# A change to a kernel

A Trainium2 kernel in raw Bass. Each change is traced through the code before it is run; then its result is given, and at the end why.

## The inputs

From the reference program:

~~~python
kernel_name = 'mk_conv_attn_hybrid_d2_conv_nchw256_r4_57004c'
~~~

The reference program's inputs, by name, type and shape:

~~~text
x: float32 [8, 64, 56, 56]
L0_conv_weight: float32 [64, 576]
L1_attn_Wq: float32 [64, 64]
L1_attn_bq: float32 [64]
L1_attn_Wk: float32 [64, 64]
L1_attn_bk: float32 [64]
L1_attn_Wv: float32 [64, 64]
L1_attn_bv: float32 [64]
L1_ffn_gate_w: float32 [64, 16]
L1_ffn_gate_b: float32 [16]
L1_ffn_w1: float32 [16, 64, 128]
L1_ffn_w2: float32 [16, 64, 128]
L1_ffn_w3: float32 [16, 128, 64]
~~~

## The kernel

This version passes the check below. Parts that the changes do not touch are left out, as marked.

~~~python
import concourse.bass as bass
from concourse import mybir
from contextlib import ExitStack
f32 = mybir.dt.float32
f32r = mybir.dt.float32r
i32 = mybir.dt.int32
u32 = mybir.dt.uint32
ALU = mybir.AluOpType
ACT = mybir.ActivationFunctionType
AX = mybir.AxisListType
BATCHES, CHANNELS, SIDE = 8, 64, 56
TOKENS = SIDE * SIDE
ROWS = 8
CHUNK = ROWS * SIDE
CHUNKS = TOKENS // CHUNK
ALL = BATCHES * CHUNKS
TILE = 112
PER = CHUNK // TILE
TILES = TOKENS // TILE
PAD = SIDE + 2
TAPS = 9
KERNEL = 3
EXPERTS, HIDDEN, TOP = 16, 128, 2
SLOTS = 128
SORTED_MOST = TOP * TOKENS // SLOTS + EXPERTS - 1
SLICE = -(-SORTED_MOST // CHUNKS)
PAIRS = SLICE // 2
SORTED_TILES = SLICE * CHUNKS
DIGIT = EXPERTS.bit_length() - 1
LAST_PAIRS = -(-(SORTED_MOST - SLICE * (CHUNKS - 1)) // 2)
ALL_PAIRS = PAIRS * (CHUNKS - 1) + LAST_PAIRS
FX_PARTS = ((0, 3), (3, PAIRS))
OCOLS = CHANNELS + 1
GN_EPS, LN_EPS = 1e-5, 1e-5
ONE = 1
ROWS_MOVED = 16 * TOP * PER
assert SLICE % 2 == 0 and TOKENS % CHUNK == 0 and 0 < LAST_PAIRS <= FX_PARTS[0][1]
# ... lines 38 to 44 stand in the diff
LAST = LATE + 2 * CHUNKS - 1
STEPS = [(0, "pre", "normed"), (1, "pre", "conv"), (2, "pre", "convolved"), (3, "pre", "tokens"),
         (4, "post", "attended"), (4, "post", "residual"), (6, "post", "norm2a"), (7, "post", "norm2b"), (8, "post", "apply2"),
         (9, "stats", "stats"), (10, "post", "turned2"), (10, "pre", "norm1a"), (11, "post", "gate"), (11, "pre", "norm1b"),
         (12, "post", "logits"), (13, "stats", "mean"), (13, "stats", "deviation"), (14, "stats", "variance"), (14, "stats", "scale"),
         (14, "pre", "apply1"), (15, "post", "picked"), (16, "pre", "turned"), (16, "post", "compared"), (16, "post", "gate_exp"),
# ... lines 51 to 57 stand in the diff
MAXIMA = (1, 2, 2, 2) + 15 * (1,) + (2, 2, 2)
MAXIMA_ROUTING = (2, 2, 2, 2, 1, 2, 1, 1, 1, 2, 1, 1, 1, 2) + 7 * (1,)
MAX_TO = 22
GROUP = 4
Z_AFTER = 2
PROBS = 7
KEY_TILES = -(-TOKENS // 128)
GIVING = TILES - KEY_TILES
OWN = PER - GIVING
GIVEN = 128 - TILE
FILLED = GIVING * TILE // GIVEN
LAST_GROUP = KEY_TILES // GROUP * GROUP - GROUP
assert sum(MAXIMA) == TILES and sum(MAXIMA_ROUTING) == TILES
assert 0 < GIVING < PER and FILLED <= KEY_TILES - OWN
SHIFT = 23
def wait_apart(engine, sem, value):
    engine.wait_ge(sem, value)
    engine.nop(nofuse=True)
def moved(count, parity):
    return (count + 1 - parity) // 2 * ROWS_MOVED
class Link:
    def __init__(self, engine, sem, start):
        self.engine, self.sem, self.start, self.count = engine, sem, start, 0
    def __call__(self, instruction, apart=False):
        instruction.then_inc(self.sem, 1)
        self.count += 1
        (wait_apart if apart else type(self.engine).wait_ge)(self.engine, self.sem, ONE + self.start + self.count)
class At:
    def __init__(self, u, c):
        self.u, self.c, self.static = u, c, isinstance(c, int)
        self.n = CHUNKS * u + c
        self.attends = 0 <= u < BATCHES
        self.ahead = self.attends and not (u == BATCHES - 1 and self.static and c == CHUNKS - 1)
        self.asks = self.attends and self.n + 2 < ALL
        self.ask_at = 18 if c else 17
        self.next_u = u + 1 if self.static and c == CHUNKS - 1 else u
        self.next_c = 0 if self.static and c == CHUNKS - 1 else c + 1
    def index(self, stage):
        return min(max(self.n - LAG[stage], 0), ALL)
    def active(self, stage):
        if stage == "stats":
            return 0 <= self.u + 2 < BATCHES
        return 0 <= self.n - LAG[stage] < ALL
    def scatters(self):
        return [CHUNKS * (self.u - 1) + c for c in SCATTERS[self.c]] if 0 <= self.u - 1 < BATCHES else []
# ... lines 103 to 111 stand in the diff
        out = [("scatter", m, j) for m in self.scatters() for j in range(PER)]
        back = [("gather", k, j) for _, k in At(*divmod(self.n + 1, CHUNKS)).combines() for j in range(PER)]
        return out + back if self.c else back + out
    def stores(self):
        if self.attends:
            return [self] if self.active("experts") else []
        if self.n >= ALL + LAG["experts"]:
            return []
        turn = ALL + LAG["experts"] - CHUNKS
        ends = self.n in (turn - 1, ALL + LAG["experts"] - 1)
        first = self.n if self.n in (ALL, turn) else self.n - 1
        return [At(*divmod(n, CHUNKS)) for n in range(first, self.n + ends) if ALL <= n < ALL + LAG["experts"]]
    def combined_before(self):
        return sum(len(At(*divmod(n, CHUNKS)).combines()) for n in range(self.n))
    def batch(self, stage):
        return (self.n - LAG[stage]) // CHUNKS
    def pair_count(self):
        return LAST_PAIRS if self.static and self.chunk("experts") == CHUNKS - 1 else PAIRS
    def pairs_before(self):
        index = self.index("experts")
        return index // CHUNKS * ALL_PAIRS + index % CHUNKS * PAIRS
    def chunk(self, stage):
        return self.index(stage) - CHUNKS * self.batch(stage)
def alone_pairs(at):
    turn = ALL + LAG["experts"] - CHUNKS
    bodies = range(ALL, turn) if at.n < turn else range(turn, ALL + LAG["experts"])
    return [(mine, pair) for mine in (At(*divmod(n, CHUNKS)) for n in bodies) for pair in range(mine.pair_count())]
def expert_steps(at):
    if at.attends:
# ... lines 141 to 145 left out
    here = [k for k, (mine, _) in enumerate(pairs) if mine.n == at.n]
    if here[-1] == len(pairs) - 1:
        here += [len(pairs) + k for k in range(3)]
    for place, k in enumerate(here):
        for name, behind in (("fx", 0), ("hidden", 1), ("gated", 1), ("down", 3), ("turn", 2)):
            if 0 <= k - behind < len(pairs):
                steps.append((at.steps() - KEY_TILES + 1 + 4 * place, name) + pairs[k - behind])
# ... lines 153 to 159 left out
def build(nc, x, conv_w, wq, bq, wk, bk, wv, bv, gate_w, gate_b, w1, w2, w3, out):
    def scratch(name, shape):
        return nc.dram_tensor(name, shape, f32, kind="Internal").ap()
    sorted_x = [scratch(f"sorted_x{p}", (2 * ALL_PAIRS * SLOTS, 2 * CHANNELS)) for p in range(2)]
    sorted_y = [scratch(f"sorted_y{p}", (2 * ALL_PAIRS * SLOTS, CHANNELS)) for p in range(2)]
    kept = scratch("kept", (ALL, TILE, PER * CHANNELS))
# ... lines 166 to 168 left out
    with ctx:
# ... lines 170 to 175 left out
        before = sb("before", [TILE, TILE])
# ... lines 177 to 212 left out
        k_a = [sb(f"k_a{p}", [128, KEY_TILES * 128], f32r) for p in range(2)]
        v_s = [sb(f"v_s{p}", [128, KEY_TILES, CHANNELS]) for p in range(2)]
# ... lines 215 to 243 left out
        digits = sb("digits", [TILE, CHUNKS, SLICE])
        code_f = sb("code_f", [TILE, CHUNKS, 2])
        codes = sb("codes", [TILE, 4, CHUNKS, 2], i32)
        slot_f = sb("slot_f", [TILE, TOP, TILES])
        slot = sb("slot", [TILE, 4, TOP, TILES], u32)
        fx = sb("fx", [SLOTS, SLICE, 2, CHANNELS])
        fxT = sb("fxT", [128, 2 * SLOTS], f32r)
        th = sb("th", [SLOTS, 2, HIDDEN])
        up = sb("up", [SLOTS, 2, HIDDEN])
        hid = sb("hid", [SLOTS, 2, HIDDEN])
        hidT = sb("hidT", [HIDDEN, 2 * SLOTS])
        fy = [sb(f"fy{p}", [SLOTS, SLICE, CHANNELS]) for p in range(2)]
        spare = (w3s[:].rearrange("p e c -> p (e c)"),
                 fx[:].rearrange("p t a c -> p (t a c)"))
        first_image = [at[:, half * CHUNK:(half + 1) * CHUNK] for at in spare for half in range(2)] + [z_s[:], xn2T[:], x_st[:]]
        got = [[sb(f"got{p}_{m}", [TILE, PER, CHANNELS]) for m in range(TOP)] for p in range(2)]
        tc = [sb(f"tc{p}", [TILE, PER, CHANNELS]) for p in range(2)]
        t_out = sb("t_out", [TILE, PER, 128])
        out_s = sb("out_s", [CHANNELS, CHUNK])
        ps_s = [pb(f"ps_s{i}", [128, 512]) for i in range(2)]
        ps_m = [pb(f"ps_m{i}", [128, 512]) for i in range(2)]
        ps_o = pb("ps_o", [128, 512])
# ... lines 266 to 271 stand in the diff
            gn_var_ready gn_rstd_ready gn_scale_ready xh_in xg_ready border_ready
            conv_done xconv_ready tt_done tok_ready ln_link ln_rstd xn_link xn_ready given xt_done
            q_done q_ready k_ready
            qa_ready max_done max_red maxneg_ready shiftT_done shift_ready s_done p_ready pv_done
            z_ready outp_done o_link o_used t_out_dma
            ln2_link r_rstd xn2_link r_xn_ready r_t_done r_t_ready logit_done r_link gates_link logit_used gate_d_ready gate_e_ready
            gate_ready picks_ready total_done total_ready rank_done rank_ready rt_link slots_ready experts_ready
            zeroed scattered0 scattered1 fx_a_in fx_b_in fx_t_done fxT_ready h_done th_ready f_link hid_ready ht_done
            ht_ready y_done fy_ready fy_out0 fy_out1 gathered0 gathered1 tc_in0 tc_in1 c_link c_ready c_t_done out_ready
            stored""".split()
        s = {n: ctx.enter_context(nc.semaphore(n)) for n in names}
        block = ctx.enter_context(nc.Block())
        def cols(c):
            return bass.ds(c * CHUNK, CHUNK)
        def tiles(c):
            return bass.ds(c * PER, PER)
        def tokens_of(n):
            return slice(n % TOKS * PER, (n % TOKS + 1) * PER)
        def key_tiles(p):
            return k_a[p][:].rearrange("p (t k) -> p t k", k=128)
        def keys_of(p, c):
# ... lines 293 to 296 left out
            return [(0, own, k[:, KEY_TILES - OWN:KEY_TILES, 0:TILE]), (own, CHUNK, k[:, 0:FILLED, TILE:128])]
# ... lines 298 to 304 left out
        def _(sp):
# ... lines 306 to 312 left out
            for m, w in enumerate((wq, wk, wv)):
# ... lines 314 to 320 left out
            def load_halo(b, c, count):
                wait_apart(sp, s["xconv_ready"], ONE + count)
                for half in range(2):
                    rows = halo(At(b - 1, c), half)
                    first = c * ROWS - 1 + half + rows.start
                    sp.dma_start(xh[64 * half:64 * half + 64, rows, :].rearrange("p h w -> p (h w)"),
                                 x_v[b, :, bass.ds(first * SIDE, (rows.stop - rows.start) * SIDE)])\
# ... lines 328 to 331 left out
            def load_slice(at, part):
# ... lines 333 to 336 left out
                first, last = FX_PARTS[part]
                if active and first < count:
# ... lines 339 to 341 left out
                    if at.active("experts"):
                        wait_apart(sp, s["fx_t_done"], ONE + at.pairs_before() + min(last, at.pair_count()))
                    last = min(last, count)
                    sp.dma_start(fx[:, 2 * first:2 * last, :, :].rearrange("p t a c -> p t (a c)"),
                                 sorted_x[b % 2][bass.ds((c * SLICE + 2 * first) * SLOTS, 2 * (last - first) * SLOTS)]
                                 .rearrange("(t p) c -> p t c", p=SLOTS)).then_inc((s["fx_a_in"], s["fx_b_in"])[part], 16)
# ... lines 348 to 353 left out
            def load_expert_weights(pair):
                wait_apart(sp, s["w12_ready"], ONE + pair)
                for half in range(2):
                    for m, w in enumerate((w1, w2)):
                        sp.dma_start((th, up)[m][64 * half:64 * half + 64],
                                     w[bass.ds(pair * 2, 2)].rearrange("e c h -> c e h")).then_inc(s["w12_in"], 16)
            def give(at):
                wait_apart(sp, s["xn_ready"], ONE + at.index("pre") + 1)
                for q in range(TILE // GIVEN):
                    sp.dma_start(v_s[at.batch("pre") % 2][TILE:128, q:FILLED:TILE // GIVEN, :],
                                 v_give[q * GIVEN:(q + 1) * GIVEN, :, :]).then_inc(s["given"], 16)
            def store_experts(at):
                for mine in at.stores():
                    e, b, many = mine.index("experts"), mine.batch("experts"), 2 * mine.pair_count()
                    wait_apart(sp, s["fy_ready"], ONE + mine.pairs_before() + mine.pair_count())
# ... lines 369 to 371 left out
                    sp.dma_start(sorted_y[b % 2][bass.ds(mine.chunk("experts") * (SLICE * SLOTS), many * SLOTS)]
                                 .rearrange("(t p) c -> p t c", p=SLOTS), fy[e % 2][:, 0:many, :]).then_inc(s[f"fy_out{e % 2}"], 16)
            def store_out(k):
                wait_apart(sp, s["out_ready"], ONE + k + 1)
                sp.dma_start(out_v[k // CHUNKS, :, cols(k % CHUNKS)], out_s[:]).then_inc(s["stored"], 16)
            def body(at, following=None):
                if at.active("stats"):
                    load_stats(at)
                for _, k in at.combines():
                    if k >= LATE_CHUNK + 2:
                        continue
                    if k >= 1:
                        wait_apart(sp, s["c_ready"], ONE + k - 1)
                    sp.dma_start(tc[k % 2][:].rearrange("p a c -> p (a c)"),
                                 kept[bass.ds(k, 1)].rearrange("a p c -> (a p) c")).then_inc(s[f"tc_in{k % 2}"], 16)
                if at.active("post"):
                    r = at.index("post")
                    wait_apart(sp, s["o_used"], ONE + r + 1)
                    sp.dma_start(kept[bass.ds(r, 1)].rearrange("a p c -> (a p) c"),
                                 t_now[:].rearrange("p a c -> p (a c)")).then_inc(s["t_out_dma"], 16)
                if at.active("pre") and following is not None:
                    b, c = following
                    load_halo(b, c, at.index("pre") + 1)
                if at.active("pre") and at.c == CHUNKS - 1:
                    give(at)
                if 0 <= at.n < EXPERTS // 2:
                    load_expert_weights(at.n)
                if not at.attends:
                    store_experts(at)
                load_slice(at, 0)
                for place, k in at.combines():
                    if place == 0:
                        store_out(k)
                load_slice(at, 1)
                for place, k in at.combines():
                    if place == 1:
                        store_out(k)
                if at.attends:
                    store_experts(at)
            load_halo(0, 0, 0)
            sp.wait_ge(s["stats_done"], ONE + CHUNKS)
            sp.dma_start(w3s[:], w3.rearrange("e h c -> h e c")).then_inc(s["w3_in"], 16)
            load_stats(LEADS[0])
            for at, nxt in zip(LEADS, LEADS[1:] + [At(0, 0)]):
                load_halo(nxt.u + 1, nxt.c, at.index("pre") + 1)
                if nxt.u < 0:
                    load_stats(nxt)
            give(LEADS[-1])
            for n in range(LAST + 1):
                at, nxt = [At(*divmod(m, CHUNKS)) for m in (n, n + 1)]
                body(at, (nxt.u + 1, nxt.c) if nxt.u + 1 < BATCHES else None)
            sp.wait_ge(s["stored"], ONE + 16 * ALL)
        @block.gpsimd
        def _(pool):
            g = nc.gpsimd
            for n in names:
                if n not in ("zeroed", "scattered0", "scattered1", "gathered0", "gathered1"):
                    g.sem_inc(s[n], 1)
            g.sem_inc(started, 1)
            pool.wait_ge(started, 1)
# ... lines 432 to 445 left out
            for first, last in FX_PARTS:
                for j in range(2 * (last - first)):
                    chain(g.memset(digit[:, 2 * first + j:2 * first + j + 1], float(EXPERTS ** j)))
            chain(g.iota(expert_i[:], pattern=[[1, EXPERTS]], base=0, channel_multiplier=0))
            chain(g.iota(tile_i[:], pattern=[[SLOTS, SORTED_TILES]], base=0, channel_multiplier=0))
# ... lines 451 to 455 left out
            for p in range(2):
                chain(g.memset(v_s[p][96:128, :, :], 0.0))
                chain(g.memset(v_s[p][0:TILE, :, 0:1], 1.0))
                chain(g.memset(key_tiles(p)[:, FILLED:KEY_TILES, TILE:128].bitcast(f32), 0.0))
# ... lines 460 to 469 left out
            def zero(p, c):
                many = min(SLICE, 2 * ALL_PAIRS - c * SLICE)
                for half in range(2):
                    g.dma_start(sorted_x[p][c * SLICE * SLOTS:(c * SLICE + many) * SLOTS, half * CHANNELS:(half + 1) * CHANNELS]
                                .rearrange("(t p) c -> p t c", p=SLOTS), fy[0][:, 0:many, :])\
                        .then_inc(s["zeroed"], 16)
            def scatter(m, j):
# ... lines 477 to 479 left out
                for k in range(TOP):
                    g.indirect_dma_start(
                        out=sorted_x[b % 2], out_offset=bass.IndirectOffsetOnAxis(ap=slot[:, b % 4, k, c * PER + j:c * PER + j + 1], axis=0),
# ... lines 483 to 491 left out
            def gather(k, j):
# ... lines 493 to 496 left out
                for m in range(TOP):
                    g.indirect_dma_start(
                        out=got[k % 2][m][:, j, :], out_offset=None, in_=sorted_y[b % 2],
                        in_offset=bass.IndirectOffsetOnAxis(ap=slot[:, b % 4, m, tile:tile + 1], axis=0)).then_inc(s[f"gathered{k % 2}"], 16)
# ... lines 501 to 506 left out
            def norm1(at):
                wait_apart(pool, s["ln_link"], ONE + (at.index("pre") + 1) * 6)
# ... lines 509 to 515 left out
            def body(at):
# ... lines 517 to 521 left out
                if later == 0 and at.active("pre"):
                    norm1(at)
                for place, (kind, chunk, j) in enumerate(at.moves()):
                    if later and place == later and at.active("pre"):
                        norm1(at)
                    if place % ROW == 0 and at.attends:
                        wait_apart(pool, s["s_done"], ONE + at.n * KEY_TILES + ROWS_AT[place // ROW])
# ... lines 529 to 543 left out
        def _(act):
            a = nc.scalar
            act.wait_ge(started, 1)
            def normed(at):
                n = at.index("pre")
                act.wait_ge(s["gn_scale_ready"], ONE + at.batch("pre") + 1)
# ... lines 550 to 557 left out
            def tokens(at):
                n = at.index("pre")
# ... lines 560 to 562 left out
                a.activation(tok[:, tokens_of(n), :].rearrange("p (h j) c -> p h j c", h=2),
                             ps_y[0:TILE, 0:PER * CHANNELS].rearrange("p (j h c) -> p h j c", j=2, h=2), ACT.Copy)\
                    .then_inc(s["tok_ready"], 1)
            def turned(at):
                n = at.index("pre")
                act.wait_ge(s["xt_done"], ONE + n + 1)
                for first, last, to in keys_of(at.batch("pre") % 2, at.c):
                    done = a.activation(to, ps_y[:, first:last].rearrange("p (t k) -> p t k", k=to.shape[2]), ACT.Copy)
                done.then_inc(s["k_ready"], 1)
            def turned2(at):
# ... lines 573 to 575 left out
                a.activation(xn2T[:], ps_y[:, 0:CHUNK], ACT.Copy).then_inc(s["r_t_ready"], 1)
# ... lines 577 to 581 left out
            def combined(k):
                act.wait_ge(s["c_t_done"], ONE + k + 1)
                act.wait_ge(s["stored"], ONE + k * 16)
                a.activation(out_s[:], ps_y[0:CHANNELS, 0:CHUNK], ACT.Copy).then_inc(s["out_ready"], 1)
                if k >= LATE_CHUNK:
                    wait_apart(act, s["out_ready"], ONE + k + 1)
                    act.dma_start(out_v[k // CHUNKS, :, cols(k % CHUNKS)], out_s[:]).then_inc(s["stored"], 16)
                    if k + 2 < ALL:
                        wait_apart(act, s["c_ready"], ONE + k + 1)
                        act.dma_start(tc[k % 2][:].rearrange("p a c -> p (a c)"),
                                      kept[bass.ds(k + 2, 1)].rearrange("a p c -> (a p) c")).then_inc(s[f"tc_in{k % 2}"], 16)
            def expert(at, name, pair):
                f = at.pairs_before() + pair
                if name == "fx":
                    act.wait_ge(s["fx_t_done"], ONE + f + 1)
                    act.wait_ge(s["h_done"], ONE + f)
                    a.activation(fxT[:], ps_z[:, 0:2 * SLOTS], ACT.Copy).then_inc(s["fxT_ready"], 1)
                elif name == "hidden":
                    act.wait_ge(s["h_done"], ONE + f + 1)
                    act.wait_ge(s["hid_ready"], ONE + f)
                    a.activation(th[:], (ps_x if at.attends else ps_s[f % 2])[:].rearrange("p (t m h) -> p t m h", t=2, m=2)[:, :, 0, :],
                                 ACT.Tanh, scale=0.5).then_inc(s["th_ready"], 1)
# ... lines 604 to 616 stand in the diff
            def next_queries(n):
                act.wait_ge(s["q_done"], ONE + n + 1)
                a.activation(q_a[:, bass.ds(n % QUERIES, 1), :].rearrange("p a c -> p (a c)"), ps_y[:, 0:CHUNK], ACT.Copy)\
                    .then_inc(s["qa_ready"], 1)
            def next_shift(n):
                wait_apart(act, s["shiftT_done"], ONE + n + 1)
                a.activation(q_a[0:1, bass.ds(n % QUERIES, 1), :].rearrange("p a c -> p (a c)"), ps_y[0:1, 0:CHUNK], ACT.Copy)\
                    .then_inc(s["shift_ready"], 1)
            def body(at):
                experts = expert_steps(at)
                for i in range(at.steps()):
                    if at.attends:
                        act.wait_ge(s["s_done"], ONE + at.n * KEY_TILES + (i + 1))
                        a.activation(prob[(at.n * KEY_TILES + i) % PROBS][:], ps_s[(at.n * KEY_TILES + i) % 2][:, 0:CHUNK], ACT.Exp).then_inc(s["p_ready"], 1)
                    if i == Z_AFTER and at.active("post"):
                        act.wait_ge(s["pv_done"], ONE + (at.index("post") + 1) * KEY_TILES)
                        act.wait_ge(s["outp_done"], ONE + at.index("post"))
                        a.activation(z_s[:], ps_o[:, 0:CHUNK], ACT.Copy).then_inc(s["z_ready"], 1)
                    for step, stage, name in STEPS:
# ... lines 636 to 642 stand in the diff
                            expert(mine, name, pair)
                    if i == at.ask_at and at.asks:
                        next_queries(at.n + 2)
                    if i == SHIFT and at.ahead:
                        next_shift(at.n + 1)
            for place in range(CHUNKS + 1):
                if place < CHUNKS:
                    normed(LEADS[place])
                if place >= 1:
                    turned(LEADS[place - 1])
                if place < CHUNKS:
                    tokens(LEADS[place])
                if place in (1, 2):
                    next_queries(place - 1)
            next_shift(0)
            iterations(body)
        @block.vector
        def _(dve):
            v = nc.vector
            dve.wait_ge(started, 1)
            def last_of_image(event):
                return lambda at: event(at.u + 2) if at.static and at.c == CHUNKS - 1 else None
            def expert_weights(pair):
                dve.wait_ge(s["w12_in"], ONE + (pair + 1) * 4 * 16)
                for m, raw in enumerate((th, up)):
# ... lines 668 to 710 left out
            def border(at):
                n = at.index("pre")
# ... lines 713 to 716 left out
            def conv(at):
                n = at.index("pre")
                dve.wait_ge(s["conv_done"], ONE + n + 1)
                dve.wait_ge(s["tt_done"], ONE + n)
                v.tensor_tensor(x_conv[:], ps_z[:, 0:CHUNK // 2], x_now[:], ALU.add)\
                    .then_inc(s["xconv_ready"], 1)
            def norm1a(at):
                n = at.index("pre")
                dve.wait_ge(s["tok_ready"], ONE + n + 1)
                centre(Link(dve, s["ln_link"], n * 6), tok[:, tokens_of(n), :], ln_c, ln_s)
            def norm1b(at):
                spread(Link(dve, s["ln_link"], at.index("pre") * 6 + 3), ln_c, ln_s)
            def apply1(at):
                n, p = at.index("pre"), at.batch("pre") % 2
# ... lines 731 to 734 left out
                else:
                    parts = [(slice(0, OWN), v_s[p][0:TILE, KEY_TILES - OWN:KEY_TILES, KEYS]),
                             (slice(OWN, PER), v_give[:, :, KEYS])]
                    dve.wait_ge(s["given"], ONE + at.batch("pre") * (TILE // GIVEN) * 16)
# ... lines 739 to 755 left out
            def reduces(n, which):
                for m in which:
                    dve.wait_ge(s["max_done"], ONE + n * TILES + (m + 1))
                    v.tensor_reduce(max_part[:, m % PER, m // PER:m // PER + 1],
                                    ps_m[m % 2][0:TILE, 0:CHUNK], AX.X, ALU.max).then_inc(s["max_red"], 1)
# ... lines 761 to 811 left out
            def compared(at):
                here, link = tiles(at.chunk("post")), Link(dve, s["r_link"], at.index("post") * 4 + 2)
                link(v.tensor_copy(top_f[:], top8_i[:, :, 0:TOP]))
                for m, pick in enumerate((pick1, pick2)):
# ... lines 816 to 835 left out
            def route_rank(b, link):
                link(v.tensor_tensor_scan(flat3(upto), not_first[:], flat3(in_tile), 0.0, ALU.mult, ALU.add))
                link(v.tensor_scalar(total_i[:], upto[:, :, TILES - 1], float(SLOTS - 1), None, ALU.add))
# ... lines 839 to 842 left out
            def route_runs(b, link):
                shift = SLOTS.bit_length() - 1
# ... lines 845 to 853 left out
            def route_slots(b, link):
                v.tensor_copy(slot[:, b % 4, :, :], slot_f[:]).then_inc(s["slots_ready"], 1)
                dve.wait_ge(s["slots_ready"], ONE + b + 1)
            def route_experts(b, link, part):
# ... lines 858 to 863 left out
                if part == 4:
# ... lines 865 to 867 left out
                    for m, (first, last) in enumerate(FX_PARTS):
                        one = v.tensor_reduce(code_f[:, :, m], digits[:, :, 2 * first:2 * last], AX.X, ALU.add)
                    link(one)
                    v.tensor_copy(codes[:, b % 4, :, :], code_f[:]).then_inc(s["experts_ready"], 1)
            def expert(at, name, pair):
                f = at.pairs_before() + pair
                if name == "gated":
                    dve.wait_ge(s["th_ready"], ONE + f + 1)
                    both = (ps_x if at.attends else ps_s[f % 2])[:].rearrange("p (t m h) -> p t m h", t=2, m=2)
# ... lines 877 to 880 left out
                    v.tensor_tensor(hid[:], up[:], both[:, :, 1, :], ALU.mult).then_inc(s["hid_ready"], 1)
            def combine(k):
# ... lines 883 to 886 left out
                first, second = got[k % 2]
# ... lines 888 to 891 left out
                link(v.tensor_tensor(first[:], first[:], second[:], ALU.add))
                dve.wait_ge(s["c_t_done"], ONE + k)
                v.tensor_tensor(t_out[:, :, 0:CHANNELS], tc[k % 2][:], first[:], ALU.add).then_inc(s["c_ready"], 1)
            events = {"normed": border, "convolved": conv, "norm1a": norm1a, "norm1b": norm1b,
                      "apply1": apply1, "residual": attended, "norm2a": norm2a, "norm2b": norm2b, "apply2": apply2,
                      "logits": logits, "picked": picked, "compared": compared,
                      "gates": gates_of,
                      "stats": stats, "deviation": last_of_image(deviation), "scale": last_of_image(scale)}
            def body(at):
                routes = at.c == 0 and at.active("post")
                b = at.batch("post")
                codes_at = {4: 0, 5: 1, 9: 2, 13: 3, 17: 4} if at.c == 3 and 0 <= at.u - 1 < BATCHES else {}
                done = 0
                codes_link = Link(dve, s["rt_link"], (at.u - 1) * 25 + 12)
                link = Link(dve, s["rt_link"], b * 25)
                experts = expert_steps(at)
                for i in range(at.steps()):
                    if at.ahead:
                        reach = max_reach(at, i)
                        reduces(at.n + 1, range(done, reach))
                        done = reach
                    for step, stage, name in STEPS:
# ... lines 914 to 920 stand in the diff
                            expert(mine, name, pair)
                    if i in codes_at:
                        route_experts(at.u - 1, codes_link, codes_at[i])
                    if i == 3 and 1 <= at.n <= EXPERTS // 2:
                        expert_weights(at.n - 1)
                    if i == at.ask_at + 1 and at.asks:
                        next_queries(at.n + 2)
                    if i == MAX_TO and at.ahead:
                        max_total(at.n + 1)
                    if routes and i == 17:
                        route_pick(b)
                    if routes and i == 19:
                        route_total(b, link)
                    if routes and i == 20:
                        route_rank(b, link)
                    if routes and i == 21:
                        route_runs(b, link)
                        route_start(b, link)
                    if routes and i == 22:
                        route_slot(b, link, 0)
                    if routes and i == 23:
# ... lines 942 to 963 left out
            v.tensor_copy(wT[:].rearrange("p g k c -> p (g k c)"), ps_x[:, 0:6 * CHANNELS]).then_inc(s["wt_ready"], 1)
# ... lines 965 to 994 left out
        def _(pe):
# ... lines 996 to 998 left out
            def maxima(n, u, which):
                for m in which:
# ... lines 1001 to 1009 left out
                    for first, last, keys in keys_of(u % 2, kb):
                        done = t.matmul(ps_m[m % 2][0:TILE, first:last],
# ... lines 1012 to 1020 left out
            def scores(at, i):
# ... lines 1022 to 1025 left out
                t_of = at.n * KEY_TILES + i
                if t_of >= 2:
                    pe.wait_ge(s["p_ready"], ONE + t_of - 1)
                keys, now = slice(i * 128, (i + 1) * 128), bass.ds(at.n % QUERIES, 1)
                t.matmul(ps_s[t_of % 2][:, 0:CHUNK], k_a[p][:, keys], q_a[:, now, :].rearrange("p a c -> p (a c)"),
                         start=True, stop=False)
                t.matmul(ps_s[t_of % 2][:, 0:CHUNK], k_a[p][:, keys], q_b[:, now, :].rearrange("p a c -> p (a c)"),
                         start=False, stop=True).then_inc(s["s_done"], 1)
            def weigh(n, u, first):
                if first == 0:
                    pe.wait_ge(s["z_ready"], ONE + n)
                    pe.wait_ge(s["given"], ONE + (u + 1) * (TILE // GIVEN) * 16)
                for i in range(first, KEY_TILES if first == LAST_GROUP else first + GROUP):
                    pe.wait_ge(s["p_ready"], ONE + n * KEY_TILES + (i + 1))
                    side = 64 * (i % 2)
                    t.matmul(ps_o[side:side + CHANNELS, 0:CHUNK], v_s[u % 2][:, i, :], prob[(n * KEY_TILES + i) % PROBS][:],
                             start=(i < 2), stop=(i >= KEY_TILES - 2)).then_inc(s["pv_done"], 1)
            class Bank:
                def __init__(self):
                    self.readers = []
                def take(self, *readers):
# ... lines 1047 to 1053 stand in the diff
                bank_z.take(("xconv_ready", n + 1))
                pe.wait_ge(s["xg_ready"], ONE + n + 1)
                pe.wait_ge(s["border_ready"], ONE + edges(n))
                for down in range(2):
                    for k in range(KERNEL):
                        for half in range(2):
                            top = down + half * (ROWS // 2)
                            last = t.matmul(ps_z[64 * half:64 * half + 64, 0:CHUNK // 2], wT[:, down, k, :],
                                            xg[:, top:top + ROWS // 2, k:k + SIDE],
                                            start=(down == 0 and k == 0), stop=(down == 1 and k == KERNEL - 1))
                last.then_inc(s["conv_done"], 1)
            def tokens(at):
                n = at.index("pre")
                bank_y.take(("tok_ready", n + 1))
                wait_apart(pe, s["xconv_ready"], ONE + n + 1)
                for j in range(2):
                    last = t.transpose(ps_y[0:TILE, j * 128:(j + 1) * 128], x_conv[:, j * TILE:(j + 1) * TILE], ident[:])
                last.then_inc(s["tt_done"], 1)
            def turned(at):
                n = at.index("pre")
                bank_y.take(("k_ready", n + 1))
# ... lines 1075 to 1080 left out
            def queries(n, u, c):
                bank_y.take(("q_ready", n + 1))
                pe.wait_ge(s["k_ready"], ONE + n + 1)
                for first, last, keys in keys_of(u % 2, c):
                    t.matmul(ps_y[:, first:last], qk_hi[:], keys, start=True, stop=False)
                    done = t.matmul(ps_y[:, first:last], qk_lo[:], keys, start=False, stop=True)
                done.then_inc(s["q_done"], 1)
            def attended(at):
                r = at.index("post")
                bank_y.take(("o_used", r + 1))
# ... lines 1091 to 1095 left out
            def turned2(at):
                r = at.index("post")
                bank_y.take(("r_t_ready", r + 1))
# ... lines 1099 to 1102 left out
            def gate(at):
                r = at.index("post")
                bank_y.take(("logit_used", r + 1))
# ... lines 1106 to 1109 left out
            def combined(k):
                bank_y.take(("out_ready", k + 1))
# ... lines 1112 to 1115 left out
            def mean(at):
                if at.static and at.c == CHUNKS - 1:
                    b = at.u + 2
                    bank_y.take(("gn_var_ready", b + 1))
# ... lines 1120 to 1127 left out
            def route_total(b):
                bank_y.take(("total_ready", b + 1))
                pe.wait_ge(s["picks_ready"], ONE + b + 1)
                t.matmul(ps_y[0:TILE, 0:EXPERTS * TILES], ones[:], flat_picks, start=True, stop=True).then_inc(s["total_done"], 1)
            def route_rank(b):
                bank_y.take(("rank_ready", b + 1))
                t.matmul(ps_y[0:TILE, 0:EXPERTS * TILES], before[:], flat_picks, start=True, stop=True).then_inc(s["rank_done"], 1)
            picked = {}
            def expert(at, name, pair):
                f = at.pairs_before() + pair
                if name == "fx":
# ... lines 1139 to 1143 left out
                        pe.wait_ge(s["w3_in"], ONE + 16)
                        pe.wait_ge(s["experts_ready"], ONE + at.batch("experts") + 1)
                    bank_z.take(("fxT_ready", f + 1))
                    for j in range(2):
                        last = t.transpose(ps_z[:, j * SLOTS:(j + 1) * SLOTS],
                                           fx[:, 2 * pair + j, :, :].rearrange("p a b -> p (a b)"), ident[:])
                    last.then_inc(s["fx_t_done"], 1)
                    for part, (first, last) in enumerate(FX_PARTS):
                        if pair == first:
                            code = pe.value_load(
                                codes[0:1, at.batch("experts") % 4, bass.ds(at.chunk("experts"), 1), part:part + 1]
                                .rearrange("p a b -> p (a b)"), min_val=0, max_val=EXPERTS ** (2 * (last - first)) - 1)
                            for j in range(2 * (last - first)):
                                picked[2 * (f - pair + first) + j] = (code >> (j * DIGIT)) & (EXPERTS - 1)
                elif name == "hidden":
                    (bank_x if at.attends else bank_h[f % 2]).take(("hid_ready", f + 1))
                    pe.wait_ge(s["fxT_ready"], ONE + f + 1)
                    for j in range(2):
                        for part in range(2):
                            last = t.matmul((ps_x if at.attends else ps_s[f % 2])[:, j * 2 * HIDDEN:(j + 1) * 2 * HIDDEN], fxT[:, j * SLOTS:(j + 1) * SLOTS],
                                            w12[part][:, bass.ds(picked[2 * f + j], 1), :].rearrange("p a b -> p (a b)"),
# ... lines 1165 to 1181 stand in the diff
            events = {"conv": conv, "tokens": tokens, "turned": turned,
                      "attended": attended, "turned2": turned2, "gate": gate, "mean": mean,
                      "variance": variance}
# ... lines 1185 to 1192 stand in the diff
                    for bank in (bank_turn, bank_down):
                        bank.readers = [("max_red", ALL * TILES)]
                bank_y.readers = [] if at.attends and at.c else \
                    [("k_ready", pre), ("logit_used", post), ("out_ready", at.combined_before()),
                     ("rank_ready", min(max(at.u - (at.c == 0), 0), BATCHES)),
                     ("gn_var_ready", min(max(at.u + 2, 0), BATCHES))]
                routes = at.static and at.c == 0 and at.active("post")
                done = 0
                experts = expert_steps(at)
                for i in range(at.steps()):
                    if at.attends:
                        scores(at, i)
                    reach = max_reach(at, i)
                    if at.ahead:
                        maxima(at.n + 1, at.next_u, range(done, min(done + 1, reach)))
                    first = i - 1 - GROUP
                    if i % GROUP == 1 and first >= 0 and at.attends:
                        weigh(at.n, at.u, first)
                    if i == 1 and at.active("post"):
                        weigh(at.index("post"), at.batch("post"), LAST_GROUP)
                    if at.ahead:
                        maxima(at.n + 1, at.next_u, range(min(done + 1, reach), reach))
                        done = reach
                    if i == at.ask_at and at.asks:
                        queries(at.n + 2, *divmod(at.n + 2, CHUNKS))
                    for step, stage, name in STEPS:
# ... lines 1219 to 1225 stand in the diff
                            expert(mine, name, pair)
                    if i == SHIFT and at.ahead:
                        bank_y.take()
                        shift(at.n + 1)
                    if routes and i == 19:
                        route_total(at.batch("post"))
                    if routes and i == 20:
                        route_rank(at.batch("post"))
            mean(FIRST)
            variance(FIRST)
            bank_y.take()
            twice = tok[0:CHANNELS].rearrange("p t c -> p (t c)")
            pe.wait_ge(s["aug_ready"], ONE + 1)
            t.matmul(ps_y[:, 0:128], wq_a[:].rearrange("p a c -> p (a c)"), wk_a[:].rearrange("p a c -> p (a c)"),
                     start=True, stop=True)
            t.transpose(ps_y[:, 128:128 + CHANNELS], wv_a[:].rearrange("p a c -> p (a c)"), ident[0:CHANNELS, 0:CHANNELS])\
                .then_inc(s["qk_prod_done"], 1)
            pe.wait_ge(s["w_twice"], ONE + 1)
            for m in range(6):
                last = t.transpose(ps_x[:, m * CHANNELS:(m + 1) * CHANNELS], twice[:, m * 128:(m + 1) * 128],
                                   ident[0:CHANNELS, 0:CHANNELS])
# ... lines 1247 to 1264 left out
            bank_y.take()
# ... lines 1266 to 1271 left out
def kernel(**inputs):
# ... lines 1273 to 1281 left out
    args.append(nc.dram_tensor("out_x", (BATCHES, CHANNELS, SIDE, SIDE), f32, kind="ExternalOutput").ap())
    build(nc, *args)
    return run_bass_kernel_spmd(nc, [arrays], core_ids=[0]).results[0]["out_x"]
~~~

## The check

Each version is built for the chip and then run in the instruction-level simulator with its race detector on. The run must end, and the outputs must be finite and agree with the reference within bounds. A version can fail by a data race, a semaphore race, a deadlock, NaN or inf, wrong values, a read of memory that it has not written, or a refusal by the build. The simulator fills memory that was never written with NaN and refuses most reads of bytes that still belong to an earlier tile.

## Change 1, to the kernel above

~~~diff
--- before.py
+++ after.py
@@ -38,7 +38,8 @@
 LAG = {"pre": -CHUNKS, "post": 1, "experts": CHUNKS + 4}
 SCATTERS = ((0,), (1, 2), (3, 4), (5, 6), (), (), ())
 ROW, ROWS_AT = 3, (8, 13, 18, 23)
-COMBINES = {5: (0, 1), 6: (2, 3), 8: (4, 5), 9: (6,)}
+COMBINES = {5: (0, 1), 6: (2,), 8: (3, 4), 9: (5,), 10: (6,)}
+COMBINES_LAST = {5: (0, 1), 6: (2, 3), 7: (4, 5), 8: (6,)}
 COMBINE_AT, COMBINED_AT = (0, 18, 21), (2, 21, 23)
 LATE = ALL + 5
 LATE_CHUNK = ALL - 2 * CHUNKS
@@ -51,7 +52,7 @@
          (17, "post", "gates")]
 EXPERT_STEPS = sorted(
     (3 + 4 * g + at, order, name, g) for g in range(PAIRS) for at, order, name in
-    ((0, 1, "fx"), (1, 3, "hidden"), (2, 4, "gated"), (3, 0, "turn"), (4, 2, "down")))
+    ((0, 1, "fx"), (1, 3, "hidden"), (2, 4, "gated"), (4, 0, "turn"), (5, 2, "down")))
 QUERIES = 3
 TOKS = CHUNKS + 2
 KEYS = slice(1, CHANNELS)
@@ -103,9 +104,17 @@
     def combines(self):
         if self.n >= LATE:
             return [(2, ALL - 2 * CHUNKS + self.n - LATE)] if self.n <= LAST else []
-        image, place = (self.u - 3, self.c + CHUNKS) if self.c < 3 else (self.u - 2, self.c)
-        chunks = COMBINES[place] if place in COMBINES and 0 <= image < BATCHES - 2 else ()
+        chunks = ()
+        for image, place in ((self.u - 3, self.c + CHUNKS), (self.u - 2, self.c)):
+            table = COMBINES_LAST if image == BATCHES - 3 else COMBINES
+            if place in table and 0 <= image < BATCHES - 2:
+                chunks = table[place]
+                break
         return [(slot + 2 - len(chunks), CHUNKS * image + c) for slot, c in enumerate(chunks)]
+    def combine_at(self, place):
+        return KEY_TILES if self.n == ALL and place == 1 else COMBINE_AT[place]
+    def combined_at(self, place):
+        return KEY_TILES + 2 if self.n == ALL and place == 1 else COMBINED_AT[place]
     def steps(self):
         return 2 * KEY_TILES if self.n == ALL else KEY_TILES
     def moves(self):
@@ -266,6 +275,7 @@
         ps_x = pb("ps_x", [128, 512])
         ps_y = pb("ps_y", [128, 512])
         ps_z = pb("ps_z", [128, 512])
+        ps_r = ps_z[:, 2 * SLOTS:4 * SLOTS]
         started = ctx.enter_context(nc.semaphore("started"))
         names = """weights_in w12_in w_twice wt_done wt_ready aug_link aug_ready qk_prod_done qk_hi_ready qk_ready consts pool_chain
             w12_link w12_ready image_in w3_in x_st_in stats_done gn_link gn_mean_ready gn_mean_done gn_dev_ready gn_var_done
@@ -604,13 +614,13 @@
                 elif name == "turn":
                     act.wait_ge(s["ht_done"], ONE + f + 1)
                     act.wait_ge(s["y_done"], ONE + f)
-                    a.activation(hidT[:], (ps_z if at.attends else ps_m[0])[:, 0:2 * SLOTS], ACT.Copy).then_inc(s["ht_ready"], 1)
+                    a.activation(hidT[:], (ps_r if at.attends else ps_m[0])[:, 0:2 * SLOTS], ACT.Copy).then_inc(s["ht_ready"], 1)
                 elif name == "down":
                     act.wait_ge(s["y_done"], ONE + f + 1)
                     if pair == 0:
                         act.wait_ge(s[f"fy_out{at.index('experts') % 2}"], ONE + at.index("experts") // 2 * 16)
                     a.activation(fy[at.index("experts") % 2][:, 2 * pair:2 * pair + 2, :],
-                                 (ps_x if at.attends else ps_m[1])[:, 0:2 * CHANNELS].rearrange("p (t c) -> p t c", c=CHANNELS),
+                                 (ps_r if at.attends else ps_m[1])[:, 0:2 * CHANNELS].rearrange("p (t c) -> p t c", c=CHANNELS),
                                  ACT.Copy, scale=0.5).then_inc(s["fy_ready"], 1)
             events = {"normed": normed, "tokens": tokens, "turned": turned,
                       "turned2": turned2, "gate_exp": gate_exp}
@@ -636,7 +646,7 @@
                         if step == i and name in events and at.active(stage):
                             events[name](at)
                     for place, k in at.combines():
-                        if i == COMBINED_AT[place]:
+                        if i == at.combined_at(place):
                             combined(k)
                     for step, name, mine, pair in experts:
                         if step == i:
@@ -914,7 +924,7 @@
                         if step == i and name in events and at.active(stage):
                             events[name](at)
                     for place, k in at.combines():
-                        if i == COMBINE_AT[place]:
+                        if i == at.combine_at(place):
                             combine(k)
                     for step, name, mine, pair in experts:
                         if step == i:
@@ -1047,7 +1057,7 @@
                     for name, count in self.readers:
                         wait_apart(pe, s[name], ONE + count)
                     self.readers = list(readers)
-            bank_x, bank_y, bank_z, bank_turn, bank_down = Bank(), Bank(), Bank(), Bank(), Bank()
+            bank_x, bank_y, bank_z, bank_r, bank_turn, bank_down = Bank(), Bank(), Bank(), Bank(), Bank(), Bank()
             bank_h = [Bank(), Bank()]
             def conv(at):
                 n = at.index("pre")
@@ -1165,17 +1175,17 @@
                                             start=(part == 0), stop=(part == 1))
                     last.then_inc(s["h_done"], 1)
                 elif name == "turn":
-                    (bank_z if at.attends else bank_turn).take(("ht_ready", f + 1))
+                    (bank_r if at.attends else bank_turn).take(("ht_ready", f + 1))
                     pe.wait_ge(s["hid_ready"], ONE + f + 1)
                     for j in range(2):
-                        last = t.transpose((ps_z if at.attends else ps_m[0])[:, j * SLOTS:(j + 1) * SLOTS], hid[:, j, :],
+                        last = t.transpose((ps_r if at.attends else ps_m[0])[:, j * SLOTS:(j + 1) * SLOTS], hid[:, j, :],
                                            ident[:])
                     last.then_inc(s["ht_done"], 1)
                 elif name == "down":
-                    (bank_x if at.attends else bank_down).take(("fy_ready", f + 1))
+                    (bank_r if at.attends else bank_down).take(("fy_ready", f + 1))
                     pe.wait_ge(s["ht_ready"], ONE + f + 1)
                     for j in range(2):
-                        last = t.matmul((ps_x if at.attends else ps_m[1])[:, j * CHANNELS:(j + 1) * CHANNELS], hidT[:, j * SLOTS:(j + 1) * SLOTS],
+                        last = t.matmul((ps_r if at.attends else ps_m[1])[:, j * CHANNELS:(j + 1) * CHANNELS], hidT[:, j * SLOTS:(j + 1) * SLOTS],
                                         w3s[:, bass.ds(picked[2 * f + j], 1), :].rearrange("p a b -> p (a b)"),
                                         start=True, stop=True)
                     last.then_inc(s["y_done"], 1)
@@ -1185,8 +1195,9 @@
             def body(at):
                 pre, post = (at.index(n) for n in ("pre", "post"))
                 if at.n <= ALL:
-                    bank_x.readers = [("fy_ready", at.pairs_before())]
-                    bank_z.readers = [("ht_ready", at.pairs_before()), ("xconv_ready", pre)]
+                    bank_x.readers = [("hid_ready", at.pairs_before())]
+                    bank_r.readers = [("fy_ready", at.pairs_before())]
+                    bank_z.readers = [("fxT_ready", at.pairs_before()), ("xconv_ready", pre)]
                 if at.n == ALL:
                     for bank in bank_h:
                         bank.readers = [("p_ready", ALL * KEY_TILES)]
@@ -1219,7 +1230,7 @@
                         if step == i and name in events and at.active(stage):
                             events[name](at)
                     for place, k in at.combines():
-                        if i == COMBINED_AT[place]:
+                        if i == at.combined_at(place):
                             combined(k)
                     for step, name, mine, pair in experts:
                         if step == i:
~~~

### Trace

1. The hunks in order:
   - The `COMBINES` table is re-spaced, and `COMBINES_LAST` is added for image 5.
   - `turn` moves from 3+4g+3 to 3+4g+4, and `down` moves to 3+4g+5.
   - `combines()` searches two (image, place) pairs. `combine_at` and `combined_at` move place 1 of n=56 to steps 25 and 27.
   - `ps_r = ps_z[:, 256:512]` is a new view of the ps_z tensor.
   - ACT `turn` and `down` read `ps_r` while attending, where they read ps_z and ps_x before.
   - ACT, DVE and PE take the new combine steps.
   - PE gets a new `bank_r` tracker. `turn` and `down` write ps_r under it.
   - At body start, bank_x waits on hid_ready, bank_r on fy_ready, and bank_z on fxT_ready and xconv_ready.

2. Sizes. SORTED_MOST = 6272//128 + 15 = 64, SLICE = 10, PAIRS = 5, LAST_PAIRS = 2, ALL_PAIRS = 32, KEY_TILES = 25. With g=4, `turn` falls at 3+16+4 = 23 and `down` at 24. Both lie inside `range(25)`, so no expert step is dropped while attending.

3. Do the new combines cover each chunk once?
   - For an ordinary image: c=5 gives (0,1), c=6 gives (2,), then with u-3, c=1 (place 8) gives (3,4), c=2 gives (5,), and c=3 (place 10) gives (6,).
   - At c=3 the first pair is place 10 and the second is place 3, which is in no table. The search takes image u-3.
   - Image 5: u=7 c=5 gives (0,1), c=6 gives (2,3), n=56 gives (4,5), n=57 gives (6,). The late list starts at n=61 with chunk 42.
   - Image 4 ends at u=7, c=3, before image 5 starts at c=5. Order is kept and `combined_before` counts the same function.

4. Do the Pool moves still fit `ROWS_AT[place // ROW]`, at most 12 places? c=0: back for c=1 is 8 gathers plus 4 scatters, 12. c=1: 8 scatters plus 4 gathers, 12. c=2: 8+4, 12. At n=55 there are 8 gathers. The index reaches 3 at most, which is in range. The gather's waits are left out. Image 5's experts end at n = 41+11 = 52, before the gathers at n=55.

5. n=56 has 50 steps, so steps 25 and 27 exist on DVE, PE and ACT alike. `combine` comes first on DVE and `combined` on PE and ACT two steps later, the same relation as 18 and 21. No wait cycle shows here.

6. bank_x now carries only the hidden product. PE `hidden` takes `("hid_ready", f + 1)`, and the next one waits for hid_ready of the previous pair. DVE raises hid_ready at its last read of ps_x, and that read follows ACT's th_ready. Starting each body with `hid_ready` at pairs_before is the same count. This closes for ps_x.

7. hid and hidT reuse with the later turn: DVE `gated(g+1)` is at step 9+4g, after PE `turn(g)` at 7+4g. The lines that guard hid are left out (877-880). `hidden(g+1)` comes after `down(g)` on PE (order 2 before 3), so h_done(g+1) follows turn(g) in PE program order, and matmuls complete in that order. gated(g+1) needs th_ready, which needs h_done(g+1). hid is safe. hidT: ACT turn waits `y_done` ≥ ONE+f, so the previous down has finished.

8. ps_r itself. turn(f) waits for fy_ready f through bank_r, and down(f) waits for ht_ready f+1. Within columns 256:512 everything is ordered.

9. What about the bank? `ps_z = pb("ps_z", [128, 512])` is f32: 512 × 4 = 2048 bytes, exactly one bank. ps_r is the upper 1024 bytes of the same bank, on the same 128 partitions. The Trainium skill's PSUM page says two engines in one bank and quadrant at once raise a collision even on disjoint columns, and that guarding must be by bank and quadrant. So bank_z and bank_r need each other's readers.

10. Pair g=0, step 7 of an attending body with active experts (n ≥ 11), on PE:
    - `EXPERT_STEPS` sorts (7, 0, turn, 0) before (7, 1, fx, 1).
    - turn(0): bank_r.take, wait hid_ready, two transposes into ps_z[:,256:512], ht_done++.
    - fx(1): `bank_z.take(("fxT_ready", f + 1))` waits on what fx(0) left, fxT_ready for pair 0. That was raised around step 3, long since met. Then two transposes into ps_z[:,0:256].
    
    On ACT: turn(0) waits ht_done and copies ps_z[:,256:512] to hidT.

11. Is there any wait between ACT's hidT read and PE's fx(1) write? ht_ready is first waited on by PE in down(0), at step 8. The fx wait on an incoming slice comes from SP and does not count ht_ready. Program order on PE places fx(1) directly after turn(0), and ht_done releases ACT at that same moment. The ACT read and the TensorE write overlap in one bank and quadrant with nothing between them.

12. Could scores order it? `scores` waits p_ready for the tile two earlier, and it comes before turn in step 7. It cannot cover a read that starts after ht_done. It closes nothing.

13. The reverse pair: after hidT, ACT goes on to fx(1) and reads ps_z[:,0:256]. PE at step 8 runs down(0): bank_r.take(ht_ready), ht_ready wait, then matmuls into ps_r. fxT_ready for pair 1 is waited on only by `hidden(1)`, which is ordered after `down(0)`. A second unordered pair.

14. Body edge: down(4) at step 24 writes ps_r and ACT copies it to fy. The next body's conv at step 1 takes bank_z with fxT_ready and xconv_ready, not fy_ready. It writes ps_z[:,0:224] beside that ACT read. DVE's conv read of ps_z is likewise held apart from ACT's fy read by neither tracker.

15. has_written: the start=True matmuls in ps_r clear bits of the whole bank, but conv's accumulation is issued in one run with no down inside it. Sums stay intact.

16. Weighing: the combine tables, step counts and data dependencies hold. The fault is one bank under two independent trackers, met at the first attending body with experts, pair 0 against pair 1, and repeated each pair. Values may stay right in a simulator, but the race detector should report the ACT read against the TensorE write in the ps_z bank. The forecast is a PSUM bank conflict; the remaining doubt is whether the detector works by bank or only by bytes.

Verdict before the run: it fails with a data race (chance of passing: 20 in 100).

### Result

The version failed with a data race.

~~~text
PsumBankConflict: PSUM bank conflict (core 0): Activation READ(ps_z) and the earlier PE WRITE(ps_z) both use PSUM bank 7, partitions 0-31, and nothing orders them: the earlier instruction is PE instruction #1804 and engine Activation is only synchronized with PE instructions through #1802.
Prior Instruction I-27374 :  PE Matmult out=[dt.float32@ps_z_set+128:[[512, 128], [1, 128]]] in=[dt.float32@ident_set:[[128, 128], [1, 128]], dt.float32@fx_set+384:[[1280, 128], [1, 128]]] start_tensor_calc=True stop_tensor_calc=True is_transpose=True tile_size=(128, 128) tile_position=(0, 0)  update:S[fx_t_done]++1
Current Instruction I-7414 : ACT Activation wait:S[y_done]>=1 out=[dt.float32@hidT_set:[[256, 128], [1, 256]]] in=[dt.float32@ps_z_set+256:[[512, 128], [1, 256]], 0, 1, 0] func=ActivationFunctionType.Copy  update:S[ht_ready]++1
~~~

## Trying a fix

Step 11 found it: #1802 ends turn(0); #1804, reading fx_set+384, is fx(1)'s second transpose, after the last PE instruction Activation knows. ACT's hidT copy reads bank 7 beside it. One tracker must order ps_z and ps_r, with fy_ready across bodies (steps 13 and 14).

~~~diff
--- before.py
+++ after.py
@@ -115,5 +115,5 @@
         return KEY_TILES if self.n == ALL and place == 1 else COMBINE_AT[place]
     def combined_at(self, place):
-        return KEY_TILES + 2 if self.n == ALL and place == 1 else COMBINED_AT[place]
+        return KEY_TILES + 11 if self.n == ALL and place == 1 else COMBINED_AT[place]
     def steps(self):
         return 2 * KEY_TILES if self.n == ALL else KEY_TILES
@@ -1058,5 +1058,6 @@
                         wait_apart(pe, s[name], ONE + count)
                     self.readers = list(readers)
-            bank_x, bank_y, bank_z, bank_r, bank_turn, bank_down = Bank(), Bank(), Bank(), Bank(), Bank(), Bank()
+            bank_x, bank_y, bank_z, bank_turn, bank_down = Bank(), Bank(), Bank(), Bank(), Bank()
+            bank_r = bank_z
             bank_h = [Bank(), Bank()]
             def conv(at):
@@ -1197,6 +1198,5 @@
                 if at.n <= ALL:
                     bank_x.readers = [("hid_ready", at.pairs_before())]
-                    bank_r.readers = [("fy_ready", at.pairs_before())]
-                    bank_z.readers = [("fxT_ready", at.pairs_before()), ("xconv_ready", pre)]
+                    bank_z.readers = [("fy_ready", at.pairs_before()), ("xconv_ready", pre)]
                 if at.n == ALL:
                     for bank in bank_h:
~~~

Each bank user now waits for the previous reader; PE and ACT share their order, so no cycle arises there. Step 5 likely missed a deadlock at n=56: ACT's combined(40) at 27 needs chunk 39 stored; SP's store follows load_slice, needing fx(2) at 34, which needs ACT's fx(1) at 30. Step 36 breaks it. Left-out guards for the new combine places remain the risk. Chance of passing: 77 in 100.

The patched version passed the check.

The run confirms the patch as a whole, in the simulator and not on a chip. It cures the conflict. The separate tracking of `turn` and `down` is given up: `fx` waits for `ht_ready`, conv for `fy_ready`, `down` for `fxT_ready`. "One tracker must" is too strong: two trackers holding each other's readers would do. The deadlock follows from the printed `fx_t_done` wait of `load_slice`, but the lines that set its guards are left out; neither it nor the move to step 36 was tested alone.

## Why change 1 failed

The deciding rule is the message's, and the Trainium skill's page on PSUM agrees: two engines may not use one bank and quadrant together, even on disjoint columns. In the starting kernel `turn` stood in `ps_z` under `bank_z`, so `fx` waited for `ht_ready`, and `down` stood in `ps_x`. A chip can be harmed: that page measured `PSUM_COLLISION` and wrong data for the reader.

The trace in hindsight. The forecast was right. Steps 9 to 11 decided it, down to pairs 0 and 1.

Step 5 is false in "two steps later, the same relation as 18 and 21": 18 to 21 is three steps, 25 to 27 is two. Its "No wait cycle shows here" is doubtful: if the left-out guards of `load_slice` let its printed `fx_t_done` wait run, chunk 39's store closes a cycle at n=56. No run settles it.

Step 13's pair is sound, though not the one reported; in the patched version `down` waits for `fxT_ready` through the shared tracker. Its "only by `hidden(1)`" overlooks `fx` of pair 2, which also waits for it, but later.

Step 14 claims conv writes "beside that ACT read", yet conv also waits for `xg_ready`. Its setter is left out, likely ACT's `normed`, which follows the `fy` copy; that overlap is unproved.

Step 16's doubt is settled: the detector works by bank and partitions. Its "repeated each pair" goes too far: the last pair of a body has no `fx` behind its `turn`.

To carry over. When a PSUM tensor that fills one bank is split into column views, check that any two accesses by different engines to the views are ordered wherever they share a quadrant, reads against reads included.
